# A change to a kernel

A Trainium2 kernel in raw Bass. Each change is traced through the code before it is run; then its result is given, and at the end why.

## The inputs

From the reference program:

~~~python
kernel_name = 'mk_perceiver_d1_seqx_r4_138c11'
~~~

The reference program's inputs, by name, type and shape:

~~~text
x: float32 [32, 64, 256]
ctx_1024: float32 [32, 1601, 256]
L0_xattn_Wq: float32 [256, 256]
L0_xattn_bq: float32 [256]
L0_xattn_Wk: float32 [256, 256]
L0_xattn_bk: float32 [256]
L0_xattn_Wv: float32 [256, 256]
L0_xattn_bv: float32 [256]
L0_xattn_Wp: float32 [256, 256]
L0_xattn_bp: float32 [256]
L0_attn_attn_circuit_params: float32 [16, 16]
L0_attn_ffn_circuit_params: float32 [16]
L0_attn_w1: float32 [1024, 16]
L0_attn_b1: float32 [1024]
L0_attn_w2: float32 [256, 1024]
L0_attn_b2: float32 [256]
L0_attn_gamma1: float32 [256]
L0_attn_beta1: float32 [256]
L0_attn_gamma2: float32 [256]
L0_attn_beta2: float32 [256]
L0_ffn_sg: float32 [704, 256]
L0_ffn_su: float32 [704, 256]
L0_ffn_sd: float32 [256, 704]
L0_ffn_rg: float32 [7, 704, 256]
L0_ffn_ru: float32 [7, 704, 256]
L0_ffn_rd: float32 [7, 256, 704]
L0_ffn_wr: float32 [7, 256]
L0_ffn_rb: float32 [7]
~~~

## The kernel

This version passes the check below. Parts that the changes do not touch are left out, as marked.

~~~python
import numpy as np
from contextlib import ExitStack
import concourse.bass as bass
from concourse import mybir
F32 = mybir.dt.float32
F32R = mybir.dt.float32r
ALU = mybir.AluOpType
ACT = mybir.ActivationFunctionType
AX = mybir.AxisListType
P = 128
B, SQ, D = 32, 64, 256
SK = 1601
H, HD = 16, 16
NC = D // P
PAIRS = H // 2
KG = 401
QK = 4
KT = 13
W = KT * 32
SKP = QK * W
TILES_A_STEP = 2
NT = B * SQ // P
NH = NC * B
KSTEPS = NC * QK
VSTEPS = -(-KT // TILES_A_STEP)
# ... lines 26 to 32 stand in the diff
HALF = PAIRS // NC
RING, TURNED = 5, 6
OWN, DIAG, EXTRA, KEPT, ONES = slice(0, 2), slice(2, 34), slice(34, 35), slice(35, 36), slice(36, 68)
SCALE = float(HD) ** 0.5
EPS = 1e-5
FF = 1024
FC = FF // P
E, EI = 7, 704
EC = -(-EI // P)
NEXP = E + 1
TOK = B * SQ
GT = 4
NG = NT // GT
BR = 256
BJ = BR // P
TOPK = 2
NBLK = (TOPK * TOK + E * (BR - 1)) // BR
HEAD = TOK // BR // 2
NALL = NBLK + 2 * HEAD
SLOTS = NBLK * BJ
PLACES = (1 + TOPK * NT) * P
ASIDE = 528
COMBINED_IN = {NALL - 3: range(0, 4), NALL - 2: range(4, 9), NALL - 1: range(9, NT)}
TWO_PI_PARTS = (6.28125, 2.0 * np.pi - 6.28125)
ROUND = 12582912.0
def quads(h):
    return ((1, 0), (1, 1), (0, 0), (0, 1)) if h % 3 == 1 else ((0, 0), (0, 1), (1, 0), (1, 1))
def turned_slot(h, i):
    return (i, (4, 5, 0, 1)[i], 2 + i)[h % 3]
def steps_in(h):
    n = h // 2
# ... lines 64 to 72 stand in the diff
        self.eng, self.sem, self.n = eng, sem, 0
    def __call__(self, ins):
        self.n += 1
        ins.then_inc(self.sem, 1)
        return self.n
    def wait(self, n=None):
        self.eng.wait_ge(self.sem, self.n if n is None else n)
def attention_and_circuit(nc, ctxT, x, wq, bq, wk, bk, wv, bv, wp, rows, ident, marks, x1_scr, x1_mv, x1_by, x1_rs, x1_ex, w1, b1, w2, wr, rb, rows_scr,
                          wgu, wd, tri, counts):
    with ExitStack() as ctx:
        sb = lambda n, s, d=F32: ctx.enter_context(nc.sbuf_tensor(n, s, d))
        ps = lambda n, s: ctx.enter_context(nc.psum_tensor(n, s, F32))
        sem = lambda n: ctx.enter_context(nc.semaphore(n))
        with ExitStack() as circuit:
            sbc = lambda n, s, d=F32: circuit.enter_context(nc.sbuf_tensor(n, s, d))
            psc = lambda n, s: circuit.enter_context(nc.psum_tensor(n, s, F32))
# ... lines 89 to 108 left out
        keys = sb("a_keys", [P, NC, QK * KG])
        v_even = sb("a_v0", [P, KT, D])
        q_all, q_own = sb("a_q", [P, NC, TOK]), sb("a_qown", [P, 2, NC, 2, SQ])
        probs = sb("a_probs", [P, RING, HALF, W])
        pT = sb("a_pT", [P, TURNED, HALF, W])
        v_odd = sb("a_v1", [P, KT, D])
# ... lines 115 to 126 left out
        wp_sb = sb("a_wp", [P, NC, D])
# ... lines 128 to 131 left out
        nmax, lowest, bias = sb("a_nmax", [P, 2, 2 * HALF]), sb("a_low", [2 * HALF, 2, 32]), sb("a_bias", [P, 4, 2 * HALF])
        esum, extra, sums = sb("a_esum", [P, 2, HALF, 4]), sb("a_ex", [P, HALF]), sb("a_sums", [P, 2, HALF, 4])
        sums_in = sb("a_sin", [P, HALF, 4, 32])
        scale_T, o_part = sb("a_sT", [P, 2 * SQ]), sb("a_op", [P, 2, SQ])
        oT = sb("a_oT", [P, NC, P])
        x_t = sb("a_x", [P, D])
        x_stats = sb("a_xst", [P, 6])
        ps_s, ps_k0, ps_m, ps_o, ps_k1 = ps("a_pss", [P, HALF, 512]), ps("a_psk", [P, 512]), ps("a_psm", [P, 512]), ps("a_pso", [P, 512]), ps("a_psl", [P, 512])
        step_bank = lambda at: ps_k1 if at % 2 else ps_k0
# ... lines 141 to 149 left out
        kv_filled, kv_copied = sem("a_kvf"), sem("a_kvc")
        s_filled, max_ready, max_turned, max_reduced, max_spread, bias_ready = (
            sem("a_sf"), sem("a_mr"), sem("a_mt"), sem("a_mre"), sem("a_ms"), sem("a_br"))
        exp_done, extra_ready, sums_ready, sums_spread, turned = sem("a_ed"), sem("a_er"), sem("a_sur"), sem("a_sus"), sem("a_tu")
        o_filled, sums_filled, sum_inverse, o_scaled_done, o_normed = sem("a_of"), sem("a_suf"), sem("a_sui"), sem("a_od"), sem("a_on")
        y_filled, x1_biased, x1_ready, x1_summed, x1_free = sem("a_yf"), sem("a_xb"), sem("a_x1r"), sem("a_x1s"), sem("a_x1f")
# ... lines 156 to 183 left out
        PE_ORDER = order(
            "weigh.0 project.0 turn_q.0 expand.0 expand.1 expand.2 expand.3 expand.4 expand.5 expand.6 expand.7 contract.0 turn_q.1 expand.8 "
# ... lines 186 to 200 left out
        ANGLES_IN = {(NH - 2, 1): (0, 1), (NH - 2, 2): (2,), (NH - 2, 3): (3,), (NH - 1, 1): (4,), (NH - 1, 2): (5,)}
# ... lines 202 to 205 left out
        row_bank = lambda i: (ps_k0[:], ps_m[:], ps_o[:], ps_k1[:])[i % 4]
        @block.sync
        def _(sp):
# ... lines 209 to 215 left out
            load_x(1, slice(GT, 2 * GT))
            load_x(2, slice(2 * GT, NT))
            sp.dma_start(w_raw[:, 0], wk).then_inc(w_loaded, 16)
            sp.dma_start(w_raw[:, 1], wv).then_inc(w_loaded, 16)
            sp.dma_start(first_ctx[:, 0], ctxT[0]).then_inc(first_loaded, 16)
            for dst, src in ((bk_sb[:], bk), (bv_sb[:], bv), (wp_sb[:], wp), (bp_sb[:], rows[:, 0])):
                sp.dma_start(dst, src).then_inc(const_loaded, 16)
            sp.wait_ge(first_loaded, 16)
            sp.dma_start(first_ctx[:, 1], ctxT[1]).then_inc(first_loaded, 16)
            sp.wait_ge(q_filled, NC * NG)
            def period(h):
                n, k = h // 2, h % 2
                t = h // 4 - 1
                if h % 4 == 0 and t >= 0:
                    sp.wait_ge(x1_free, 16 * t + 1)
                    sp.dma_start(x_t[:], x[t]).then_inc(x_loaded, 16)
# ... lines 232 to 238 stand in the diff
                period(h)
            sp.wait_ge(kv_filled, STEPS * B)
            for dst, src in ((row[:], rows), (id_sb[:], ident), (b1_sb[:], b1), (w2_sb[:], w2), (wr_sb[:], wr), (rb_sb[:], rb)):
                sp.dma_start(dst, src).then_inc(loaded, 16)
# ... lines 243 to 249 stand in the diff
            sp.wait_ge(o_filled, 2 * B)
            for dst, src in ahead:
                sp.dma_start(dst, src).then_inc(stored, 16)
            sp.wait_ge(zeroed, HEADS_ZERO)
            sp.dma_start(rows_scr[0:P, :], heads[:, NT - 1, :]).then_inc(zero_stored, 16)
            for g in range(len(GROUPS)):
                sp.wait_ge(centred[3], g + 1)
                t0, n = GROUPS[g]
                for k in range(TOPK):
                    r0 = (1 + k * NT + t0) * P
                    sp.dma_start(rows_scr[r0:r0 + n * P, :].rearrange("(t p) d -> p t d", p=P), a[:, tiles(g), :]).then_inc(stored, 16)
            sp.wait_ge(stored, 16 * (len(ahead) + TOPK * len(GROUPS)))
        @block.gpsimd
        def _(pool):
            def ctx_high(n, k, src):
                nc.gpsimd.tensor_tensor(out=tick[:], in0=tick[:], in1=tick[:], op=ALU.mult).then_inc(ticked, 1)
                nc.gpsimd.tensor_copy(c_hi[:, n % 2, k], src).then_inc(ctx_hi_done, 1)
            def ctx_low(n, k, src):
                pool.wait_ge(ctx_hi_done, NC * (n - 1) + k + 1)
                for q in range(QK):
                    cols = slice(q * W, (q + 1) * W)
                    last = nc.gpsimd.tensor_tensor(out=c_lo[:, n % 2, k, cols], in0=src[:, cols], in1=c_hi[:, n % 2, k, cols].bitcast(F32), op=ALU.subtract)
                last.then_inc(ctx_split, 1)
# ... lines 273 to 279 stand in the diff
                at = HALF * h + i
                e, r = quads(h)[i]
                pool.wait_ge(exp_done, HALF * (at + 1))
                if at > 0:
                    pool.wait_ge(sums_ready, at)
                nc.gpsimd.tensor_scalar(extra[:], probs[:, at % RING, :, KG - 1], mark[:, EXTRA], None, ALU.mult).then_inc(extra_ready, 1)
                pool.wait_ge(extra_ready, at + 1)
                nc.gpsimd.tensor_tensor(out=sums[:, h % 2, :, 2 * e + r], in0=esum[:, h % 2, :, 2 * e + r], in1=extra[:], op=ALU.subtract).then_inc(sums_ready, 1)
            def spread_sums(h):
                pool.wait_ge(sums_ready, HALF * (h + 1))
                if h > 0:
                    pool.wait_ge(sums_filled, h)
                nc.gpsimd.tensor_tensor(out=sums_in[:].rearrange("p j q b -> p (j q) b"),
                                        in0=sums[:, h % 2].rearrange("p j q -> p (j q)").unsqueeze(2).to_broadcast([P, 4 * HALF, 32]),
                                        in1=mark[:, DIAG].unsqueeze(1).to_broadcast([P, 4 * HALF, 32]), op=ALU.mult).then_inc(sums_spread, 1)
            nc.gpsimd.memset(rows_expo[:], -0.5).then_inc(cleared, 1)
# ... lines 296 to 310 left out
            def period(h):
                n, k = h // 2, h % 2
                less_extra(h, 0)
                if n + 2 < B:
                    if k == 0:
                        pool.wait_ge(kv_filled, STEPS * (n + 1))
# ... lines 317 to 326 left out
            for h in range(NH - 4):
# ... lines 328 to 343 left out
            pool.wait_ge(kv_filled, STEPS * (B - 1))
            for i in range(len(GROUPS) - 1):
                pool.dma_start(x1[:, tiles(i), :], x1_scr[tiles(i)].rearrange("t p d -> p t d")).then_inc(x1_loaded[i], 16)
            period(NH - 4)
            angles_by(0, slice(0, NT - 2))
            period(NH - 3)
            less_extra(NH - 2, 0)
            less_extra(NH - 2, 1)
            pool.wait_ge(kv_filled, STEPS * B)
            nc.gpsimd.memset(expo[:], -0.5).then_inc(expo_set, 1)
            for i in range(0, NT // 2, 4):
                nc.gpsimd.memset(heads[:, i:i + 4, :], 0.0).then_inc(zeroed, 1)
            less_extra(NH - 2, 2)
            for i in range(NT // 2, NT, 4):
                nc.gpsimd.memset(heads[:, i:i + 4, :], 0.0).then_inc(zeroed, 1)
            less_extra(NH - 2, 3)
            spread_sums(NH - 2)
            less_extra(NH - 1, 0)
            pool.wait_ge(by_set, 6)
            pool.wait_ge(x1_loaded[group_of[KNOWN_IN // 2]], 16)
            pool.wait_ge(centred[0], KNOWN_IN // 2)
            for i in range(KNOWN_IN, NT - 2):
# ... lines 366 to 372 stand in the diff
            less_extra(NH - 1, 3)
            spread_sums(NH - 1)
            pool.wait_ge(turned, HALF * NH)
            nc.gpsimd.memset(w1_sb[:].bitcast(F32), 0.0).then_inc(zeroed, 1)
            nc.gpsimd.memset(q_heads[:], 0.0).then_inc(zeroed, 1)
            nc.gpsimd.memset(qc[:, :, 0], 0.0).then_inc(zeroed, 1)
            nc.gpsimd.memset(qT[:].bitcast(F32), 0.0).then_inc(zeroed, 1)
            pool.wait_ge(loaded, 16 * 7)
            pool.wait_ge(zeroed, W1_ZERO)
            nc.gpsimd.tensor_copy(w1_sb[0:3 * HD, :], w1_raw).then_inc(w1_split, 1)
            pool.wait_ge(w1_split, 1)
            nc.gpsimd.tensor_tensor(out=w1_sb[2 * HD:3 * HD, :], in0=w1_raw[2 * HD:, :], in1=w1_sb[2 * HD:3 * HD, :].bitcast(F32), op=ALU.subtract).then_inc(w1_split, 1)
            pool.wait_ge(w1_split, 2)
            pool.wait_ge(expo_set, 2)
            for stage, g in POOL_ORDER:
                if stage == "by":
                    angles_by(1, slice(NT - 2, NT))
                    continue
                n = int(stage[-1])
                pool.wait_ge(var_done[n], g + 1)
# ... lines 393 to 404 stand in the diff
                                         accum_out=esum[:, h % 2, j, 2 * e + r:2 * e + r + 1]).then_inc(exp_done, 1)
            def copy_bias(group):
                act.wait_ge(max_spread, group + 1)
                nc.scalar.copy(bias[:, group % 4, :], ps_m[:, P:P + 2 * HALF]).then_inc(bias_ready, 1)
            def copy_steps(steps):
                for n, s in steps:
                    at = STEPS * n + s
                    act.wait_ge(kv_filled, at + 1)
                    kind, *of = order_of(n)[s]
# ... lines 414 to 420 stand in the diff
                        if n > 1:
                            act.wait_ge(o_filled, NC * (n - 1))
                        if t < KT - 1:
                            nc.scalar.copy(v_of(n)[:, t:t + 2, :], step_bank(at)[:].rearrange("p (t d) -> p t d", t=2)).then_inc(kv_copied, 1)
                        else:
                            nc.scalar.activation(v_of(n)[:, t, :], step_bank(at)[:, 0:D], ACT.Identity, scale=mark[:, KEPT]).then_inc(kv_copied, 1)
            def copy_rows(g):
                for k in range(NC):
                    i = NC * g + k
                    act.wait_ge(q_rows_filled, i + 1)
                    nc.scalar.copy(rowsT[:, k, tokens(g)], row_bank(i)).then_inc(q_rows_copied, 1)
            def queries(g):
                act.wait_ge(wq_loaded, 64)
                for m in range(NC):
                    i = NC * g + m
                    act.wait_ge(q_filled, i + 1)
                    nc.scalar.activation(q_all[:, m, tokens(g)], ps_s[:, i % 4, :], ACT.Identity, bias=bq_sb[:, m:m + 1]).then_inc(q_ready_all, 1)
            def angles(i):
# ... lines 439 to 441 left out
                if 2 * i + 1 >= KNOWN_IN:
                    act.wait_ge(kv_filled, STEPS * B)
# ... lines 444 to 447 left out
                act.wait_ge(first_loaded, 16)
                nc.scalar.copy(c_hi[:, 0, k], first_ctx[:, 0, k, :]).then_inc(ctx0_hi_done, 1)
            act.wait_ge(cleared, 1)
            nc.scalar.activation(esum[:, 0, 0, 0:1], rows_expo[:, 0:1], ACT.Exp).then_inc(cleared, 1)
            copy_rows(0)
            act.wait_ge(w_loaded, 32)
            nc.scalar.copy(w_hi[:], w_raw).then_inc(w_hi_done, 1)
            copy_rows(1)
            queries(0)
            copy_rows(2)
            first_high(0)
            queries(1)
            copy_rows(3)
            first_high(1)
            queries(2)
# ... lines 463 to 491 stand in the diff
            act.wait_ge(kv_filled, STEPS * B)
            def centre(g, n, out, src):
                act.wait_ge(scale_set[n], g + 1)
                if n == 1 and sum(GROUPS[g]) > NT // 2:
                    act.wait_ge(w1_split, 2)
                cols = slice(HD if n == 1 and g < Q_FIRST else 0, D)
                for i in each(g):
                    last = nc.scalar.activation(out[:, i, cols], src[:, i, cols], ACT.Identity, bias=shift[:, i:i + 1], scale=rstd[:, i:i + 1])
                last.then_inc(centred[n], 1)
            for stage, g in ACT_ORDER:
                f = lambda z: flat(z, g)
                if stage == "table":
                    nc.scalar.activation(first_sin[:], x1_ex[:, 0:1], ACT.Sin)
                elif stage == "centre_q":
                    act.wait_ge(scale_set[1], g + 1)
# ... lines 507 to 534 left out
                elif stage == "relu":
                    i, j, g = g, g % FC, g // FC
                    n = GROUPS[g][1]
                    if j == 0 and g == 0:
                        act.wait_ge(o_filled, 2 * B)
                    if j == 0 and g == 1:
                        act.wait_ge(x1_summed, 2 * NT)
                    if j == 0 and g > 1:
                        act.wait_ge(f_filled, units_to(g - 2))
                    act.wait_ge(h_filled, i + 1)
                    nc.scalar.activation(hT[:, g % 2, j, 0:n * P], ps_h[:, i % 2, 0:n * P], ACT.Relu, bias=b1_sb[:, j:j + 1]).then_inc(h_copied, 1)
                elif stage == "centre2":
                    centre(g, 2, a, c)
                elif stage == "centre3":
                    centre(g, 3, a, x1)
                elif stage == "copy_x":
                    act.wait_ge(xt_filled, g + 1)
                    if g > 3:
                        act.wait_ge(l_filled, g - 3)
                    nc.scalar.copy(xT[:, g % 4].rearrange("p k d -> p (k d)"), ps_x[:, g % 2, :]).then_inc(xt_copied, 1)
        @block.vector
        def _(dve):
# ... lines 557 to 563 stand in the diff
                elif at == 2:
# ... lines 565 to 570 stand in the diff
                dve.wait_ge(max_turned, group + 1)
                nc.vector.tensor_reduce(lowest[:, group % 2, :], ps_m[0:2 * HALF, 0:P].rearrange("u (g b) -> u b g", g=QK), AX.X, ALU.min).then_inc(max_reduced, 1)
            def turn(h, i):
                at = HALF * h + i
                dve.wait_ge(exp_done, HALF * (at + 1))
                if i >= 2 and h > 0:
                    dve.wait_ge(o_filled, h)
                nc.vector.transpose(pT[:, turned_slot(h, i)].rearrange("p j k -> p (j k)"), probs[:, at % RING].rearrange("p j k -> p (j k)")).then_inc(turned, 1)
            def normalise(h):
                n, m = h // 2, h % 2
                dve.wait_ge(o_filled, h + 1)
                dve.wait_ge(sums_filled, h + 1)
                if h > 0:
                    dve.wait_ge(o_normed, h)
                nc.vector.reciprocal(scale_T[:], ps_o[:, P:2 * P]).then_inc(sum_inverse, 1)
                dve.wait_ge(sum_inverse, h + 1)
                for e in range(2):
                    cols = slice(SQ * e, SQ * (e + 1))
                    nc.vector.scalar_tensor_tensor(out=o_part[:, e, :], in0=ps_o[:, cols], scalar=mark[:, e:e + 1], in1=scale_T[:, cols],
                                                   op0=ALU.mult, op1=ALU.mult).then_inc(o_scaled_done, 1)
                dve.wait_ge(o_scaled_done, 2 * h + 2)
                b = n % 2
                nc.vector.scalar_tensor_tensor(out=oT[:, m, SQ * b:SQ * (b + 1)], in0=o_part[:, 0, :], scalar=bv_sb[:, m:m + 1],
                                               in1=o_part[:, 1, :], op0=ALU.add, op1=ALU.add).then_inc(o_normed, 1)
            def residual(t):
                dve.wait_ge(x_loaded, 16 * (t + 1))
# ... lines 597 to 603 stand in the diff
                nc.vector.bn_aggr(out=x1_mv[:, t, :], in_=x_stats[:]).then_inc(x1_summed, 1)
            def row_sums(g):
                dve.wait_ge(x_all_loaded[min(g, 2)], 16)
                for t in range(GT * g, GT * (g + 1)):
                    nc.vector.bn_stats(out=rows_stats[:, t, :], in_=x_sb[:, t, :]).then_inc(stat_done, 1)
                for t in range(GT * g, GT * (g + 1)):
                    dve.wait_ge(stat_done, t + 1)
                    nc.vector.bn_aggr(out=rows_mv[:, t, :], in_=rows_stats[:, t, :]).then_inc(aggr_done, 1)
                dve.wait_ge(aggr_done, GT * (g + 1))
                span = slice(GT * g, GT * (g + 1))
                nc.vector.tensor_scalar(rows_vare[:, span], rows_mv[:, span, 1], EPS, None, ALU.add).then_inc(rows_var_done, 1)
            def normalise_rows(g):
                dve.wait_ge(pow_done, g + 1)
                for t in range(GT * g, GT * (g + 1)):
                    nc.vector.tensor_scalar(x_sb[:, t, :], x_sb[:, t, :], rows_mv[:, t, 0:1], rows_rstd[:, t:t + 1],
                                            ALU.subtract, ALU.mult).then_inc(norm_done, 1)
# ... lines 620 to 630 left out
            row_sums(0)
            nc.vector.memset(x_t[:], 0.0).then_inc(x1_free, 1)
            normalise_rows(0)
            row_sums(1)
            normalise_rows(1)
            row_sums(2)
            normalise_rows(2)
            row_sums(3)
            normalise_rows(3)
            dve.wait_ge(w_hi_done, 1)
            nc.vector.tensor_tensor(w_lo[:], w_raw, w_hi[:].bitcast(F32), ALU.subtract).then_inc(w_split, 1)
            first_low(0)
            first_low(1)
            dve.wait_ge(wq_loaded, 64)
            dve.wait_ge(const_loaded, 16 * CONSTS)
            def period(h):
# ... lines 647 to 664 stand in the diff
                period(h)
            ch = Chain(dve, dv)
            affine_done = {}
            def v(ins):
                ch(ins)
                ch.wait()
            def sums(g, n, src):
                for i in each(g):
                    ch(nc.vector.bn_stats(out=stats[:, i, :], in_=src[:, i, :]))
                ch.wait()
                for i in each(g):
                    ch(nc.vector.bn_aggr(out=mv[:, i, :], in_=stats[:, i, :]))
                ch.wait()
                nc.vector.tensor_scalar(vare[:, tiles(g)], mv[:, tiles(g), 1], EPS, None, ALU.add).then_inc(var_done[n], 1)
            def shift_of(g, n):
                dve.wait_ge(rstd_done[n], g + 1)
# ... lines 681 to 684 left out
            for stage, g in DVE_ORDER:
                f = lambda z: flat(z, g)
                if stage == "norms":
                    normalise(NH - 1)
# ... lines 689 to 694 left out
                elif stage == "rows":
                    dve.wait_ge(loaded, 16 * 7)
                    dve.wait_ge(sums_ready, HALF * NH)
# ... lines 698 to 749 left out
        def _(pe):
# ... lines 751 to 754 left out
            def step(n, s):
                at = STEPS * n + s
                if at > 1:
                    pe.wait_ge(kv_copied, at - 1)
                if s == 0 and n > 0:
                    pe.wait_ge(ctx_split, NC * n)
                bank, slot = step_bank(at), n % 2
                kind, *of = order_of(n)[s]
                if kind == "k":
                    m, q = of
                    for k in range(NC):
                        mm = three(bank[:, 0:W], [w[:, 0, k, m * P:(m + 1) * P] for w in (w_hi, w_lo)],
                                   [c[:, slot, k].rearrange("p (t g a) -> p g t a", g=QK, a=32)[:, q] for c in (c_hi, c_lo)], k == 0, k == NC - 1)
                else:
                    for t in range(of[0], min(of[0] + TILES_A_STEP, KT)):
                        for k in range(NC):
                            mm = three(bank[:, (t % 2) * D:(t % 2 + 1) * D], [c[:, slot, k, P * t:P * (t + 1)] for c in (c_hi, c_lo)], [w[:, 1, k, :] for w in (w_hi, w_lo)], k == 0, k == NC - 1)
                mm.then_inc(kv_filled, 1)
            def scores(h, i):
                n, m = h // 2, h % 2
                at = HALF * h + i
                e, r = quads(h)[i]
                if i == 0:
# ... lines 778 to 792 stand in the diff
                    pe.wait_ge(bias_ready, group)
                nc.tensor.transpose(ps_m[0:2 * HALF, 0:P], nmax[:, group % 2, :], a_id_sb[:]).then_inc(max_turned, 1)
            def spread_max(group):
                pe.wait_ge(max_reduced, group + 1)
# ... lines 797 to 809 stand in the diff
                        if h % 3 == 1:
                            moving = pT[:].rearrange("p (e r) j k -> p e r j k", r=2)[:, 0:3:2, :, j, cols]
                        else:
# ... lines 813 to 828 stand in the diff
                for k in range(NC):
                    i = g * NC + k
                    if i >= 4:
                        pe.wait_ge(q_rows_copied, i - 3)
                    for j in range(GT):
                        mm = nc.tensor.transpose(row_bank(i)[:, j * P:(j + 1) * P], x_sb[:, GT * g + j, k * P:(k + 1) * P], a_id_sb[:])
                    mm.then_inc(q_rows_filled, 1)
            def project_in(g):
                pe.wait_ge(q_rows_copied, NC * (g + 1))
                for m in range(NC):
                    i = g * NC + m
                    if i >= 4:
                        pe.wait_ge(q_ready_all, i - 3)
                    for k in range(NC):
                        mm = nc.tensor.matmul(ps_s[:, i % 4, :], wq_sb[:, k, m * P:(m + 1) * P],
                                              rowsT[:, k, tokens(g)], start=(k == 0), stop=(k == NC - 1))
                    mm.then_inc(q_filled, 1)
            pe.wait_ge(wq_loaded, 64)
            turn_rows(0)
            project_in(0)
            turn_rows(1)
            turn_rows(2)
            project_in(1)
            turn_rows(3)
            project_in(2)
            project_in(3)
            pe.wait_ge(w_split, 1)
            pe.wait_ge(ctx0_split, NC)
            pe.wait_ge(cleared, 3)
            for s in range(FIRST_STEPS):
                step(0, s)
# ... lines 860 to 895 stand in the diff
                for _ in range(n):
# ... lines 897 to 903 stand in the diff
                    project_out(NT - 1)
                elif stage == "turn_q":
                    t0, n = GROUPS[g]
                    if g == 0:
                        pe.wait_ge(loaded, 16 * 7)
                    pe.wait_ge(q_ready, g + 1)
                    if g > 0:
                        pe.wait_ge(qt_copied, g)
                    for j in range(n):
                        mm = nc.tensor.transpose(ps_q[:, j * P:(j + 1) * P], qt[:, t0 + j].rearrange("p s d -> p (s d)").bitcast(F32), id_sb[:])
                    mm.then_inc(qt_filled, 1)
                elif stage == "expand":
                    i, j, g = g, g % FC, g // FC
                    t0, n = GROUPS[g]
                    if g == 0:
# ... lines 919 to 925 left out
                elif stage == "contract":
                    at = group_of[g]
                    if g % 2 == 0 or group_of[g - 1] != at:
                        pe.wait_ge(h_copied, FC * (at + 1))
                    if g > 1:
                        pe.wait_ge(f_added, g - 1)
                    for j in range(2):
                        n = 2 * g + j - GROUPS[at][0]
                        for m in range(FC):
                            mm = nc.tensor.matmul(ps_f[:, g % 2, j * D:(j + 1) * D], hT[:, at % 2, m, n * P:(n + 1) * P], w2_sb[:, m, :],
                                                  start=(m == 0), stop=(m == FC - 1))
                    mm.then_inc(f_filled, 1)
                elif stage == "turn_x":
# ... lines 939 to 944 left out
                    for j in range(2):
                        for k in range(NC):
                            mm = nc.tensor.transpose(ps_x[:, g % 2, (NC * j + k) * P:(NC * j + k + 1) * P], a[:, 2 * g + j, k * P:(k + 1) * P], id_sb[:])
                    mm.then_inc(xt_filled, 1)
                elif stage == "logits":
                    pe.wait_ge(xt_copied, g + 1)
                    for j in range(2):
                        i = 2 * g + j
                        for k in range(NC):
                            mm = nc.tensor.matmul(ps_l[:, i * E:(i + 1) * E], xT[:, g % 4, NC * j + k, :], wr_sb[:, k, :], start=(k == 0), stop=(k == NC - 1))
                    mm.then_inc(l_filled, 1)
    return x1, id_sb, gu_raw, d_raw, tri_sb, cnt_sb, lg
def experts(nc, out_stored, rows_scr, ys_scr, wgu, wd, acc, id_sb, gu_raw, d_raw, tri_sb, cnt_sb, lg, out):
    with ExitStack() as ctx:
        sb = lambda n, s, d=F32: ctx.enter_context(nc.sbuf_tensor(n, s, d))
        ps = lambda n, s: ctx.enter_context(nc.psum_tensor(n, s, F32))
        sem = lambda n: ctx.enter_context(nc.semaphore(n))
# ... lines 962 to 1338 left out
        def _(pe):
# ... lines 1340 to 1343 left out
            def turn_rows(b, s):
# ... lines 1345 to 1352 left out
                for k in range(NC):
                    for j in range(BJ):
                        mm = nc.tensor.transpose(ps_x[:, s, k * BR + j * P:k * BR + (j + 1) * P], xb[:, s, j, k * P:(k + 1) * P], id_sb[:])
                mm.then_inc(x_filled, 1)
            def gate_up(b, s, c):
# ... lines 1358 to 1361 left out
                for half in range(2 if c < EC - 1 else 1):
                    cols = slice((2 * c + half) * P, (2 * c + half + 1) * P)
                    for k in range(NC):
                        mm = three(bank[:, half * BR:(half + 1) * BR], [z[:, w, k, cols] for z in (gu_hi, gu_lo)],
                                   [z[:, s, k, :] for z in (x_hi, x_lo)], k == 0, k == NC - 1)
                mm.then_inc(gu_filled, 1)
# ... lines 1368 to 1371 left out
            def down(b, s):
# ... lines 1373 to 1380 left out
                for j in range(BJ):
                    for c in range(EC):
# ... lines 1383 to 1387 left out
                        else:
                            nc.tensor.matmul(out, h_hi[:, s, c, rows], d_lo[:, w, c, :], start=False, stop=False)
                            mm = nc.tensor.matmul(out, h_hi[:, s, c, rows], d_hi[:, w, c, :], start=False, stop=True)
                mm.then_inc(y_filled, 1)
# ... lines 1392 to 1409 left out
            def rank_sums():
                pe.wait_ge(taken_ready, 1)
                for i, within in enumerate((tri_sb, one_sb)):
                    mm = nc.tensor.matmul(ps_y[:, 0, i * D:i * D + NT * E], within[:], taken[:].rearrange("p e t -> p (e t)"), start=True, stop=True)
                mm.then_inc(ranks_filled, 1)
            def fill_table():
                pe.wait_ge(low_hot_ready, 4)
                pe.wait_ge(value_ready, 1)
                for c in range(KT2):
                    mm = nc.tensor.matmul(ps_x[:, 1, 0:2 * SLOTS], low_hot[:, c, :], values[:, c, :], start=(c == 0), stop=(c == KT2 - 1))
                mm.then_inc(table_filled, 1)
# ... lines 1421 to 1435 left out
def kernel(**inputs):
# ... lines 1437 to 1442 left out
    ctx = np.concatenate([ctx[:, :SK - 1].reshape(B, QK, KG - 1, D), np.broadcast_to(ctx[:, None, SK - 1:], (B, QK, 1, D))], axis=2)
    ctx = np.pad(ctx, ((0, 0), (0, 0), (0, W - KG), (0, 0))).reshape(B, QK, KT, 32, D).transpose(0, 2, 1, 3, 4).reshape(B, SKP, D)
    at = np.arange(P)
# ... lines 1446 to 1454 left out
    data = {
# ... lines 1456 to 1471 left out
        "marks": np.concatenate([(at // HD % 2)[:, None] == np.arange(2), (at % 32)[:, None] == np.arange(32), (at >= 32)[:, None],
                                 ((at % 32 < 16) | (at == 16))[:, None], np.ones((P, 32))], axis=1).astype(np.float32),
# ... lines 1474 to 1483 left out
~~~

## The check

Each version is built for the chip and then run in the instruction-level simulator with its race detector on. The run must end, and the outputs must be finite and agree with the reference within bounds. A version can fail by a data race, a semaphore race, a deadlock, NaN or inf, wrong values, a read of memory that it has not written, or a refusal by the build. The simulator fills memory that was never written with NaN and refuses most reads of bytes that still belong to an earlier tile.

## Change 1, to the kernel above

~~~diff
--- before.py
+++ after.py
@@ -26,7 +26,8 @@
 STEPS = KSTEPS + VSTEPS
 K = lambda m, q: ("k", m, q)
 V = lambda t: ("v", t)
-STEP_ORDER = [K(0, 0), K(0, 1), V(0), K(0, 2), V(2), K(0, 3), V(4), K(1, 0), V(6), K(1, 1), V(8), K(1, 2), V(10), K(1, 3), V(12)]
+STEP_ORDER = [K(0, 0), K(0, 1), K(0, 2), K(0, 3), V(0), V(2), K(1, 0), V(4), K(1, 1), K(1, 2), K(1, 3), V(6), V(8), V(10), V(12)]
+FIRST_TILES = 8
 FIRST_ORDER = [K(0, 0), K(0, 1), K(0, 2), K(0, 3), K(1, 0), K(1, 1), V(0), K(1, 2), K(1, 3), V(2), V(4), V(6), V(8), V(10), V(12)]
 FIRST_STEPS = QK
 order_of = lambda n: STEP_ORDER if n else FIRST_ORDER
@@ -64,9 +65,9 @@
     if h < 0:
         plan = [[(0, 4), (0, 5), (0, 6)], [(0, 7), (0, 8), (0, 9)], [(0, 10), (0, 11), (0, 12)], [(0, 13), (0, 14), (1, 0)]]
     elif h % 2 == 0:
-        plan = [[(n + 1, 1), (n + 1, 2)], [(n + 1, 3), (n + 1, 4)], [(n + 1, 5), (n + 1, 6)], [(n + 1, 7), (n + 1, 8)]]
+        plan = [[(n + 1, 1)], [(n + 1, 2), (n + 1, 3)], [(n + 1, 4), (n + 1, 5)], [(n + 1, 6), (n + 1, 7), (n + 1, 8)]]
     else:
-        plan = [[(n + 1, 9), (n + 1, 10)], [(n + 1, 11), (n + 1, 12)], [(n + 1, 13), (n + 1, 14)], [(n + 2, 0)]]
+        plan = [[(n + 1, 9)], [(n + 1, 10), (n + 1, 11)], [(n + 1, 12), (n + 1, 13)], [(n + 1, 14), (n + 2, 0)]]
     return [[z for z in quarter if z[0] < B] for quarter in plan]
 class Chain:
     def __init__(self, eng, sem):
@@ -232,7 +233,7 @@
                 if n + 2 < B:
                     sp.wait_ge(ctx_split, NC * (n + 1) + k)
                     load_ctx(n + 2, k)
-                if h % 4 == 0 and t >= 0:
+                if h % 4 == 1 and t >= 0:
                     sp.wait_ge(x1_summed, 2 * t + 2)
                     sp.dma_start(x1_scr[t], x_t[:]).then_inc(x1_free, 16)
             for h in range(NH - 2):
@@ -243,7 +244,7 @@
             sp.wait_ge(x1_free, 16 * (NT - 1) + 1)
             sp.dma_start(x_t[:], x[NT - 1]).then_inc(x_loaded, 16)
             sp.dma_start(x1[:, NT - 2, :], x1_scr[NT - 2]).then_inc(x1_loaded[group_of[-1]], 16)
-            sp.wait_ge(s_filled, HALF * NH)
+            sp.wait_ge(s_filled, HALF * HALF * NH)
             sp.dma_start(w1_raw, w1).then_inc(loaded, 16)
             sp.wait_ge(x1_summed, 2 * NT)
             sp.dma_start(x1[:, NT - 1, :], x_t[:]).then_inc(x1_loaded[group_of[-1]], 16)
@@ -273,7 +274,7 @@
             def own_queries(n):
                 pool.wait_ge(q_ready_all, NC * (n // 8 + 1))
                 if n > 1:
-                    pool.wait_ge(s_filled, HALF * 2 * (n - 1))
+                    pool.wait_ge(s_filled, HALF * HALF * NC * (n - 1))
                 for e in range(2):
                     nc.gpsimd.tensor_scalar(q_own[:, n % 2, :, e, :], q_all[:, :, n * SQ:(n + 1) * SQ], mark[:, e:e + 1], None, ALU.mult).then_inc(q_owned, 1)
             def less_extra(h, i):
@@ -366,7 +367,7 @@
                 last = nc.gpsimd.tensor_scalar(u[:, i, :], x1[:, i, :], x1_by[:, 0, i:i + 1], x1_by[:, 1, i:i + 1], ALU.mult, ALU.add)
             last.then_inc(centred[0], 1)
             less_extra(NH - 1, 1)
-            pool.wait_ge(s_filled, HALF * NH)
+            pool.wait_ge(s_filled, HALF * HALF * NH)
             pool.wait_ge(o_filled, NC * (B - 1))
             nc.gpsimd.memset(c[:].rearrange("p t (h d) -> p (t h) d", d=HD)[:, :, 0], 0.0).then_inc(zeroed, 1)
             less_extra(NH - 1, 2)
@@ -393,12 +394,12 @@
                 nc.gpsimd.tensor_tensor(out=rstd[:, tiles(g)], in0=vare[:, tiles(g)], in1=expo[:, tiles(g)], op=ALU.pow).then_inc(rstd_done[n], 1)
         @block.scalar
         def _(act):
-            def exponentials(h, i):
+            def exponentials(h, i, some=range(HALF)):
                 at = HALF * h + i
                 e, r = quads(h)[i]
                 group = 2 * h + i // 2
                 act.wait_ge(bias_ready, group + 1)
-                for j in range(HALF):
+                for j in some:
                     z = probs[:, at % RING, j, 0:KG]
                     at_bias = HALF * (i % 2) + j
                     nc.scalar.activation(z, z, ACT.Exp, bias=bias[:, group % 4, at_bias:at_bias + 1], scale=-1.0,
@@ -414,7 +415,7 @@
                     if kind == "k":
                         m, q = of
                         if n > 0:
-                            act.wait_ge(s_filled, HALF * (2 * (n - 1) + m + 1))
+                            act.wait_ge(s_filled, HALF * HALF * (NC * (n - 1) + m + 1))
                         nc.scalar.activation(keys[:, m, q * KG:(q + 1) * KG], step_bank(at)[:, 0:KG], ACT.Identity, bias=bk_sb[:, m:m + 1]).then_inc(kv_copied, 1)
                     else:
                         t = of[0]
@@ -463,29 +464,40 @@
             queries(3)
             act.wait_ge(const_loaded, 16 * CONSTS)
             copy_steps([(0, s) for s in range(FIRST_STEPS)])
+            FORMER, LATTER = range(HALF // 2), range(HALF // 2, HALF)
             def period(h):
                 steps = steps_in(h)
                 if h >= 0:
-                    exponentials(h, 1)
+                    exponentials(h, 1, FORMER)
                     copy_bias(2 * h + 1)
+                    exponentials(h, 1, LATTER)
                 copy_steps(steps[0])
                 for i in ANGLES_IN.get((h, 1), ()):
                     angles(i)
                 if h >= 0:
-                    exponentials(h, 2)
+                    exponentials(h, 2, FORMER)
+                copy_steps(steps[1][:1])
                 for i in ANGLES_IN.get((h, 2), ()):
                     angles(i)
-                copy_steps(steps[1])
+                if h >= 0:
+                    exponentials(h, 2, LATTER)
+                copy_steps(steps[1][1:])
                 if h + 1 < NH:
                     copy_bias(2 * h + 2)
                 if h >= 0:
-                    exponentials(h, 3)
+                    exponentials(h, 3, FORMER)
+                copy_steps(steps[2][:1])
+                if h >= 0:
+                    exponentials(h, 3, LATTER)
                 for i in ANGLES_IN.get((h, 3), ()):
                     angles(i)
-                copy_steps(steps[2])
+                copy_steps(steps[2][1:])
                 if h + 1 < NH:
-                    exponentials(h + 1, 0)
-                copy_steps(steps[3])
+                    exponentials(h + 1, 0, FORMER)
+                copy_steps(steps[3][:1])
+                if h + 1 < NH:
+                    exponentials(h + 1, 0, LATTER)
+                copy_steps(steps[3][1:])
             for h in range(-1, NH):
                 period(h)
             act.wait_ge(expo_set, 1)
@@ -557,7 +569,6 @@
             def take_scores(h, i):
                 at = HALF * h + i
                 group = 2 * h + i // 2
-                dve.wait_ge(s_filled, at + 1)
                 if at >= RING:
                     dve.wait_ge(sums_ready, at - RING + 1)
                     dve.wait_ge(turned, at - RING + 1)
@@ -565,6 +576,7 @@
                     dve.wait_ge(ctx_split, NC)
                 for j in range(HALF):
                     at_max = HALF * (i % 2) + j
+                    dve.wait_ge(s_filled, HALF * at + j + 1)
                     nc.vector.tensor_scalar(probs[:, at % RING, j, 0:KG], ps_s[:, j, 0:KG], -SCALE, None,
                                             ALU.mult, ALU.min, accum_out=nmax[:, group % 2, at_max:at_max + 1]).then_inc(max_ready, 1)
             def reduce_max(group):
@@ -597,7 +609,7 @@
                 nc.vector.tensor_tensor(x_t[:], x_t[:], bp_sb[:], ALU.add).then_inc(x1_biased, 1)
                 dve.wait_ge(x1_biased, t + 1)
                 dve.wait_ge(y_filled, t + 1)
-                nc.vector.tensor_tensor(x_t[:], ps_m[:, D:2 * D], x_t[:], ALU.add).then_inc(x1_ready, 1)
+                nc.vector.tensor_tensor(x_t[:], ps_o[:, D:2 * D], x_t[:], ALU.add).then_inc(x1_ready, 1)
                 dve.wait_ge(x1_ready, t + 1)
                 nc.vector.bn_stats(out=x_stats[:], in_=x_t[:]).then_inc(x1_summed, 1)
                 dve.wait_ge(x1_summed, 2 * t + 1)
@@ -647,18 +659,18 @@
                 for i in range(HALF):
                     if h + 1 < NH:
                         take_scores(h + 1, i)
-                    if i == 1 and h % 4 == 0 and h > 0:
+                    if i == 2 and h > 0:
+                        normalise(h - 1)
+                    if i == 2 and h % 4 == 1 and h > 4:
                         residual(h // 4 - 1)
                     if h >= 0:
                         turn(h, i)
-                    if i == 0 and h > 0:
-                        normalise(h - 1)
                     if i % 2 == 1 and h + 1 < NH:
                         reduce_max(2 * (h + 1) + i // 2)
                     if h == NH - 1:
                         for z in TURNS_IN[i]:
                             if z == 0:
-                                dve.wait_ge(s_filled, HALF * NH)
+                                dve.wait_ge(s_filled, HALF * HALF * NH)
                             round_turns(z)
                             leave_turns(z)
             for h in range(-1, NH):
@@ -778,15 +790,15 @@
                     pe.wait_ge(q_owned, 2 * n + 2)
                     last_step = max(z for z, of in enumerate(order_of(n)) if of[0] == "k" and of[1] == m)
                     pe.wait_ge(kv_copied, STEPS * n + last_step + 1)
-                if at > 0:
-                    pe.wait_ge(max_ready, HALF * at)
-                else:
+                if at == 0:
                     pe.wait_ge(q_ready_all, NC * NG)
-                for g in range(QK):
-                    for j in range(HALF):
+                for j in range(HALF):
+                    if at > 0:
+                        pe.wait_ge(max_ready, HALF * (at - 1) + j + 1)
+                    for g in range(QK):
                         mm = nc.tensor.matmul(ps_s[32 * g:32 * g + 32, j, 0:KG], q_own[32 * j:32 * j + 32, n % 2, m, e, 32 * r:32 * r + 32],
                                               keys[32 * j:32 * j + 32, m, g * KG:(g + 1) * KG], start=True, stop=True)
-                mm.then_inc(s_filled, 1)
+                    mm.then_inc(s_filled, 1)
             def turn_max(group):
                 pe.wait_ge(max_ready, 2 * HALF * (group + 1))
                 if group > 0:
@@ -797,13 +809,16 @@
                 for g in range(QK):
                     mm = nc.tensor.matmul(ps_m[32 * g:32 * g + 32, P:P + 2 * HALF], lowest[:, group % 2, :], a_id_sb[0:2 * HALF, 0:2 * HALF], start=True, stop=True)
                 mm.then_inc(max_spread, 1)
-            def weigh(h):
+            def weigh(h, some):
                 n, m = h // 2, h % 2
-                pe.wait_ge(turned, HALF * (h + 1))
-                pe.wait_ge(kv_copied, STEPS * (n + 1))
-                if h > 0:
-                    pe.wait_ge(o_normed, h)
-                for t in range(KT):
+                if some.start == 0:
+                    pe.wait_ge(turned, HALF * (h + 1))
+                    pe.wait_ge(kv_copied, STEPS * (n + 1))
+                    if h > 0:
+                        pe.wait_ge(o_normed, h)
+                    if h % 4 == 1 and h > 4:
+                        pe.wait_ge(x1_ready, (h - 1) // 4)
+                for t in some:
                     for j in range(HALF):
                         p = HALF * m + j
                         cols = slice(32 * t, 32 * t + 32)
@@ -813,16 +828,17 @@
                             first = h % 3
                             moving = pT[:, first:first + 4, j, cols]
                         mm = nc.tensor.matmul(ps_o[32 * j:32 * j + 32, 0:P], v_of(n)[:, t, 32 * p:32 * p + 32], moving, start=(t == 0), stop=(t == KT - 1))
-                mm.then_inc(o_filled, 1)
+                if some.stop == KT:
+                    mm.then_inc(o_filled, 1)
+            def spread(h):
                 pe.wait_ge(sums_spread, h + 1)
                 for j in range(HALF):
                     mm = nc.tensor.matmul(ps_o[32 * j:32 * j + 32, P:2 * P], mark[:, ONES], sums_in[:, j].rearrange("p q b -> p (q b)"), start=True, stop=True)
                 mm.then_inc(sums_filled, 1)
             def project_out(t):
                 pe.wait_ge(o_normed, 4 * t + 4)
-                pe.wait_ge(bias_ready, min(8 * t + 10, 2 * NH))
                 for e in range(NC):
-                    mm = nc.tensor.matmul(ps_m[:, D:2 * D], oT[:, e, :], wp_sb[:, e, :], start=(e == 0), stop=(e == NC - 1))
+                    mm = nc.tensor.matmul(ps_o[:, D:2 * D], oT[:, e, :], wp_sb[:, e, :], start=(e == 0), stop=(e == NC - 1))
                 mm.then_inc(y_filled, 1)
             def turn_rows(g):
                 pe.wait_ge(norm_done, GT * (g + 1))
@@ -860,36 +876,40 @@
             scores(0, 0)
             def period(h):
                 steps = steps_in(h)
-                if h > 0:
-                    weigh(h - 1)
                 if h + 1 < NH:
                     scores(h + 1, 1)
+                if h >= 0:
+                    spread_max(2 * h + 1)
                 for z in steps[0]:
                     step(*z)
-                    if h % 4 == 0 and h > 0 and z == steps[0][0]:
-                        project_out(h // 4 - 1)
-                if h % 4 == 0 and h > 0 and not steps[0]:
+                if h % 4 == 1 and h > 4:
                     project_out(h // 4 - 1)
-                if h % 4 == 0 and h > 0:
-                    pe.wait_ge(x1_ready, h // 4)
+                if h > 0:
+                    weigh(h - 1, range(FIRST_TILES))
+                if h + 1 < NH:
+                    scores(h + 1, 2)
+                for z in steps[1][:1]:
+                    step(*z)
                 if h + 1 < NH:
                     turn_max(2 * h + 2)
-                    scores(h + 1, 2)
-                for z in steps[1]:
+                for z in steps[1][1:]:
                     step(*z)
+                if h > 0:
+                    weigh(h - 1, range(FIRST_TILES, KT))
+                    spread(h - 1)
                 if h + 1 < NH:
+                    scores(h + 1, 3)
                     spread_max(2 * h + 2)
-                    scores(h + 1, 3)
                 for z in steps[2]:
+                    step(*z)
+                if h + 2 < NH:
+                    scores(h + 2, 0)
+                for z in steps[3][:1]:
                     step(*z)
                 if h + 1 < NH:
                     turn_max(2 * h + 3)
-                if h + 2 < NH:
-                    scores(h + 2, 0)
-                for z in steps[3]:
+                for z in steps[3][1:]:
                     step(*z)
-                if h + 1 < NH:
-                    spread_max(2 * h + 3)
             for h in range(-1, NH):
                 period(h)
             def idle_work(n):
@@ -897,7 +917,8 @@
                     nc.tensor.matmul(ps_f[:, 1, 0:D], id_sb[:], w2_sb[:, 0, :], start=True, stop=True)
             for stage, g in PE_ORDER:
                 if stage == "weigh":
-                    weigh(NH - 1)
+                    weigh(NH - 1, range(KT))
+                    spread(NH - 1)
                     pe.wait_ge(loaded, 16 * 7)
                     idle_work(6)
                 elif stage == "project":
~~~

### Trace

1. The hunks, in order.
 - `STEP_ORDER`: the order of K and V steps for n > 0; new constant `FIRST_TILES = 8`.
 - `steps_in`: which kv steps fall in each quarter of a period (ps_k0, ps_k1, kv_filled, kv_copied).
 - sync: the x_t store to x1_scr moves to h % 4 == 1; the `s_filled` total is rescaled.
 - gpsimd: two `s_filled` waits rescaled (q_own reuse, memset of c).
 - scalar: `exponentials` takes a range; K copy wait rescaled; the period is interleaved anew.
 - vector: one `s_filled` wait per j; `residual` reads ps_o[:, 256:512]; `normalise` and `residual` move to i == 2.
 - tensor: scores loop j outermost with an increment per j; `weigh` split at tile 8; `spread` separate; `project_out` writes ps_o and loses its bias_ready wait; period reordered; tail calls changed.

2. Counts of s_filled. HALF = 4, NH = 64. Each `scores(h, i)` now adds 4, so at = 4h+i ends at 4·at+4 and the total is 1024 = `HALF * HALF * NH`. One head ends at 16(h+1). The K copy waits for 16(2(n-1)+m+1), which is the head 2(n-1)+m of batch n-1, the last reader of keys[:, m]. `own_queries` waits for 32(n-1): batches up to n-2. max_ready already reaches 1024, so the size of the count is nothing new.

3. ps_s banks. PE writes bank j after `pe.wait_ge(max_ready, HALF * (at - 1) + j + 1)`. For at = 5, j = 2 that is 19, and the 19th increment is take_scores at = 4, j = 2, the reader of bank 2. DVE reads bank j after `HALF * at + j + 1` = 23, which the last g matmul of that j adds. PE may then write bank 3 while DVE reads bank 2: different banks. The four g matmuls go to different quadrants of one bank and share one row tile, which is allowed; other row tiles go to other banks. The tensor engine page of the Trainium skill says that matmuls complete in program order, so the increment on g = 3 covers g = 0..2. At at = 0 the q_ready_all wait of 8 covers the ACT reads of ps_s.

4. Step order against scores. For batch n+1, period 2n holds steps 1 | 2,3 | 4,5 | 6,7,8; period 2n+1 holds 9 | 10,11 | 12,13 | 14 and (n+2,0). That is all 15. `scores(2n+2, 0)` stands after steps[2] of period 2n and needs K(0,3) = index 3: quarter 1. `scores(2n+3, 0)` in period 2n+1 needs K(1,3) = index 10: quarter 1. In period -1, `scores(1, 0)` needs FIRST_ORDER index 8: quarter 1. K(0,0) of batch n+2 needs all scores of head 2n+2, issued by `scores(h + 1, 3)` before steps[2]. K(1,0), index 6, needs head 2n+1, whose `scores(.., 3)` also stands before steps[2] of period 2n.

5. Can a V copy block? The first V of batch n+1 is index 4, in steps[2] of period 2n, and ACT waits for `o_filled` 2n, which is weigh(2n-1). PE issues both halves of weigh(h-1) = weigh(2n-1) before steps[2]. Had V stayed at index 2, the copy would have waited on a weigh half issued later than quarter 1; with this order it does not.

6. ps_o accumulation over the split. `weigh(h-1, range(8))` starts the group at t = 0. Before the second half PE issues scores (ps_s), steps (ps_k0/ps_k1) and turn_max (ps_m). None has start=True in the ps_o bank, so the bits survive. `project_out` is ahead of the first half and `spread` behind the second. The PSUM page of the Trainium skill says start clears bits of the bank, not data; the y columns therefore keep their values under weigh(4) and spread(4).

7. Does residual's ps_o read collide with PE? Period 5: `project_out(0)` waits o_normed 4, so normalise(3) has left ps_o. It is followed by weigh(4), whose condition `h % 4 == 1` is false for 4: no x1_ready wait. DVE, however, does `normalise(4)` before `residual(0)`, and it waits o_filled 5 and sums_filled 5, after the last ps_o matmul of period 5. The next ps_o writer is weigh(5) in period 6, with `x1_ready, (5-1)//4` = 1, which residual(0) adds. Last trip: project_out(14) in period 61, weigh(61) waits 15. Closed at both ends.

8. oT. project_out(t) reads it after 4t+4 normalises; normalise(4t+4) overwrites it after o_filled 4t+5, whose matmul follows project_out(t) on PE.

9. ps_m. `turn_max(g)` waits bias_ready g, `spread_max(g)` waits max_reduced g+1, `copy_bias(g)` waits max_spread g+1: one access at a time. y no longer lives there, so the removed waits `bias_ready, min(8 * t + 10, ..)` and `x1_ready, h // 4` guarded nothing else visible. `lowest` slot 1, read by spread_max(2h+1), is rewritten by reduce_max(2h+3), which waits for turn_max(2h+3), later on PE. `nmax` slot 1, read by turn_max(2h+3), is rewritten after scores(h+2, 2), in the next period. Slot 0 is rewritten after scores(h+2, 0), later than turn_max(2h+2).

10. Is there a cycle in period h? PE: scores(h+1,1) needs take(h+1,0), which needs turned 4h and sums_ready 4h, both of the former period. spread_max(2h+1) needs a reduce of the former period; it feeds copy_bias(2h+1), which stands after a half exponential that only needs bias_ready 2h+1. weigh(h-1) needs turned 4h. scores(h+1,2) needs take(h+1,1), so turn(h,0), from exp(h,0). turn_max(2h+2) needs bias_ready 2h+2, given above. scores(h+1,3) needs take(h+1,2), so turn(h,1), from exp(h,1); in DVE it precedes normalise(h-1). spread_max(2h+2) needs reduce_max(2h+2), done at i == 1. ACT copy_bias(2h+2) waits on that, after exp(h,2), which needs only the bias of 2h+1. scores(h+2,0) needs take(h+1,3), so turn(h,2) from exp(h,2), behind normalise(h-1), which spread(h-1) has fed. turn_max(2h+3) needs bias_ready 2h+3. No edge points forward.

11. kv copies inside ACT. In the even steps[3], PE step 8 needs copy 6; ACT copies 6 after exp(h+1,0) former half, whose bias copy is already done. Step 2 needs copy 0 and step 3 copy 1, both earlier. The split slices `[:1]` and `[1:]` keep the order on both engines.

12. ACT halves. exp_done still grows 4 per (h,i) in order, and each later group's bias is in another slot (group % 4). `copy_bias(2h+1)` between the halves writes slot (2h+1)%4, not the 2h%4 that the latter half reads.

13. pT reuse. turn(2,0) writes slot 2, read by weigh(0). DVE had passed `o_filled` 1 in turn(1,2). The move of normalise to i == 2 does not remove that wait.

14. x_t chain. SP at h = 4 loads after x1_free 1; at h = 5 it stores after x1_summed 2, first issuing load_ctx(4, 1), which step (4,0) at the end of period 5 needs. The stores are h = 5..61, 15 of them, all in `range(NH - 2)`; 1 + 240 = 241 = `16 * (NT - 1) + 1`. residual runs for h = 5..61, matching y_filled 1..15. The pool's read of x1_scr after `kv_filled, STEPS * (B - 1)` comes in period 59 or later, while tile 13 is stored at h = 57; its wait on x1_free, if any, is in left-out lines with an unchanged count.

15. Tail. weigh(63, range(13)) has start and stop, then spread(63), then project_out(15) after o_normed 64. residual(15) now reads ps_o instead of ps_m. Which circuit bank lies over ps_o stands in left-out lines, as do expand's waits. `idle_work` writes ps_f[:, 1] before normalise(63), in both versions, so that slot is unlikely to be ps_o. The remainder cannot be settled from printed lines.

16. Weighing. No printed line gives a fault. The riskiest new access is the DVE read of ps_o[:, 256:512] beside PE's weigh; normalise's `o_filled` wait in front of it and `pe.wait_ge(x1_ready, (h - 1) // 4)` behind it close it in the loop. The residue is the tail's reuse of that bank. The forecast is a pass.

Verdict before the run: it passes the check (chance of passing: 79 in 100).

### Result

The version passed the check. It also gave the right result on a Trainium2 chip.

## Why change 1 passed

A near version failed with a data race:

~~~text
PsumBankConflict: PSUM bank conflict (core 0): DVE READ(a_pso) and the earlier PE WRITE(a_pso) both use PSUM bank 6, partitions 0-31, and nothing orders them: the earlier instruction is PE instruction #1297 and engine DVE is only synchronized with PE instructions through #1295.
Prior Instruction I-12316 :  PE Matmult out=[dt.float32@a_pso_set+256:[[512, 128], [1, 256]]] in=[dt.float32@a_wp_set+256:[[512, 128], [1, 256]], dt.float32@a_oT_set+128:[[256, 128], [1, 128]]] start_tensor_calc=False stop_tensor_calc=True tile_size=(128, 128) tile_position=(0, 0)  update:S[a_yf]++1
[cut]
~~~

From that version to this one:

~~~diff
--- before.py
+++ after.py
@@ -883,4 +883,6 @@
                 for z in steps[0]:
                     step(*z)
+                if h % 4 == 1 and h > 4:
+                    project_out(h // 4 - 1)
                 if h > 0:
                     weigh(h - 1, range(FIRST_TILES))
@@ -896,6 +898,4 @@
                     weigh(h - 1, range(FIRST_TILES, KT))
                     spread(h - 1)
-                if h % 4 == 1 and h > 4:
-                    project_out(h // 4 - 1)
                 if h + 1 < NH:
                     scores(h + 1, 3)
~~~

The easiest place to break is bank `a_pso`. It now holds `project_out`'s output as well as the columns that `normalise` reads, so different columns still share one bank.

In the passing version, period 5 on PE issues `project_out(0)`, then `weigh(4)`, then `spread(4)`. DVE starts `normalise(4)` after `dve.wait_ge(o_filled, h + 1)` and `dve.wait_ge(sums_filled, h + 1)`. The Trainium skill's tensor engine page says matmuls complete in program order, so the increment to `sums_filled` 5 also covers the two earlier `project_out` matmuls. On the other side, `weigh(5)` is held by `pe.wait_ge(x1_ready, (h - 1) // 4)`, which is 1 and comes from `residual(0)`'s read.

The near version called `project_out(h // 4 - 1)` after `spread(h - 1)`. Then `sums_filled` released DVE while those matmuls were still to come. The message names the PE write to `a_pso+256` updating `a_yf`, #1297, with DVE synchronized only through #1295. The DVE read is likely one in `normalise(h - 1)`, and #1295 is likely the last `spread` matmul.

The deciding rule, that unordered accesses by two engines to one PSUM bank and the same partitions conflict, comes from the message and the PSUM page.

The trace in hindsight. The forecast was right. Step 7 decided it: it put `project_out(0)` ahead of `weigh(4)`, had `normalise(4)` wait for `sums_filled` 5, and closed the far side with `x1_ready`. The near run confirms that this placement matters.

Step 15 rested on left-out lines for the tail's bank overlap. No printed wait orders `idle_work` against `normalise(63)` either way, so its word "before" is not shown. That missing order supports its guess all the same: if `ps_f[:, 1]` lay in the bank of `ps_o`, the starting version, which passed, would have raced there. It says nothing of the other circuit banks. Step 14 likewise left any `x1_free` wait of the pool to unseen lines. The pass settles both doubts for the simulator's check; the correct result on the chip is a separate observation and does not prove the ordering.

To carry over. When a matmul output moves into a PSUM bank that another engine already reads, check that its matmuls precede the increment releasing that reader or wait for its read to finish, and that the bank's next PE writer after the new output's reader is released waits for that reader. Disjoint columns do not help.
